# A change to a kernel

A Trainium2 kernel in Tile. Each change is traced through the code before it is run; then its result is given, and at the end why.

## The inputs

From the reference program:

~~~python
kernel_name = 'mk_macaron_d2_jaxref_r8_cc1d8a'
~~~

The reference program's inputs, by name, type and shape:

~~~text
L0_attn_in_features: float32 [8, 512, 128]
L0_attn_W_q: float32 [128, 128]
L0_attn_W_k: float32 [128, 128]
L0_attn_W_v: float32 [128, 128]
L0_attn_W_o: float32 [128, 128]
L0_ffn_router_w: float32 [128, 8]
L0_ffn_router_b: float32 [8]
L0_ffn_W1: float32 [8, 128, 512]
L0_ffn_b1: float32 [8, 512]
L0_ffn_W2: float32 [8, 512, 128]
L0_ffn_b2: float32 [8, 128]
L1_attn_rms_mix_w: float32 [128]
L1_attn_rms_ffn_w: float32 [128]
L1_attn_Wg: float32 [128, 128]
L1_attn_bg: float32 [128]
L1_attn_Wv: float32 [128, 128]
L1_attn_bv: float32 [128]
L1_attn_Wd: float32 [128, 128]
L1_attn_bd: float32 [128]
L1_attn_W_gate: float32 [384, 128]
L1_attn_W_up: float32 [384, 128]
L1_attn_W_out: float32 [128, 384]
L1_ffn_weight: float32 [128, 128]
L1_ffn_bias: float32 [128]
~~~

## The kernel

This version passes the check below. Parts that the changes do not touch are left out, as marked.

~~~python
from contextlib import ExitStack
from itertools import islice
import concourse.bass as bass
import concourse.tile as tile
from concourse import mybir
from concourse.bass import ts
from concourse._compat import with_exitstack
F32 = mybir.dt.float32
BF16 = mybir.dt.bfloat16
I32 = mybir.dt.int32
AF = mybir.ActivationFunctionType
ALU = mybir.AluOpType
AX = mybir.AxisListType
PSUM = bass.MemoryType.PSUM
P = 128
S = 512
NT = S // P
NE = 8
NFC = 4
NH, DK = 16, 8
NR = 4
# ... lines 22 to 28 stand in the diff
    return 2 * n * S // TW + NE - 1
NTX = tiles_of(SIZES[-1])
# ... lines 31 to 36 stand in the diff
C_TILE = C_TRI + P
C_RESET = {}
C_MASK = C_TILE + NTX * NE
for n in SIZES:
    C_RESET[n] = C_MASK
    C_MASK += NE * n * NT
# ... lines 43 to 57 stand in the diff
    tc: tile.TileContext,
    x: bass.AP,
    wexp: bass.AP,
    rw: bass.AP,
    rb: bass.AP,
    wattn: bass.AP,
    wmix: bass.AP,
    wout: bass.AP,
    vecs: bass.AP,
    bq: bass.AP,
    wq8: bass.AP,
    consts: bass.AP,
    rope: bass.AP,
    future: bass.AP,
    out: bass.AP,
):
    nc = tc.nc
    nb = x.shape[1] // S
    assert nb == 8
    scale = 1.0 / float(DK) ** 0.5
    cpool = ctx.enter_context(tc.tile_pool(name="const", bufs=1))
    xpool = ctx.enter_context(tc.tile_pool(name="xs", bufs=1))
    wk = ctx.enter_context(tc.tile_pool(name="wk", bufs=2))
    small = ctx.enter_context(tc.tile_pool(name="small", bufs=4))
    rt = ctx.enter_context(tc.tile_pool(name="rt", bufs=2))
    dram = ctx.enter_context(tc.tile_pool(name="dram", bufs=1, space=bass.MemoryType.DRAM))
    p_ps = ctx.enter_context(tc.tile_pool(name="p_ps", bufs=6, space=PSUM))
    p_sm = ctx.enter_context(tc.tile_pool(name="p_sm", bufs=2, space=PSUM))
    X = []
    for b in range(nb):
        xt = xpool.tile([P, NT, P], F32, tag=f"x{b}", name=f"x{b}")
        X.append(xt)
    def load_x(b):
        nc.sync.dma_start(
            out=X[b], in_=x[:, ts(b, S)].rearrange("p (t d) -> p t d", t=NT)
        )
    def const(name, ap, dtype=F32, eng=None):
        t = cpool.tile(list(ap.shape), dtype, tag=name, name=name)
        (eng or nc.sync).dma_start(out=t, in_=ap)
        return t
    ctx.enter_context(tc.manual_schedule())
    load_x(0)
    cst = const("cst", consts)
    load_x(1)
    rw_s = const("rw_s", rw)
    rb_s = cpool.tile([P, NE], F32, tag="rb_s", name="rb_s")
    nc.sync.dma_start(out=rb_s, in_=rb.partition_broadcast(P))
    load_x(2)
    ident = cst[:, C_ID : C_ID + P]
# ... lines 107 to 113 stand in the diff
    ones = cpool.tile([P, P], F32, tag="ones", name="ones")
    nc.gpsimd.memset(ones, 1.0)
    rows_in, rows_out = [], []
    for g in range(2):
        n = max(tiles_of(len(gs[g])) for gs in GROUPS.values()) * TW
        rows_in.append(dram.tile([n, P], F32, tag=f"rows_in{g}", name=f"rows_in{g}"))
        rows_out.append(dram.tile([n, P], F32, tag=f"rows_out{g}", name=f"rows_out{g}"))
    def clear_rows(g):
        n = rows_in[g].shape[0]
        nc.sync.dma_start(
            out=rows_in[g].rearrange("(n p) c -> p n c", p=P),
            in_=zero.unsqueeze(1).to_broadcast([P, n // P, P]),
        )
    clear_rows(0)
    for b in range(3, nb):
        load_x(b)
    def const_tile(name, ap, dtype=F32):
        return cpool.tile(list(ap.shape), dtype, tag=name, name=name)
    rest_of_consts = {}
    for name, ap, dtype in (
        ("rope", rope, F32), ("wattn", wattn, F32), ("future", future, F32),
        ("vec", vecs, F32), ("wq8", wq8, F32), ("wmix", wmix, F32), ("wout", wout, F32),
    ):
        rest_of_consts[name] = (const_tile(f"{name}_s", ap, dtype), ap)
# ... lines 138 to 150 stand in the diff
        vpad.append(cpool.tile([P, NT * NH, 32], F32, tag=f"vpad{k}", name=f"vpad{k}"))
    def clear_for_attention():
        for t in nstat:
            nc.gpsimd.memset(t, 0.0)
            yield
        for t in vpad:
            nc.gpsimd.memset(t, 0.0)
            yield
            nc.gpsimd.memset(t[:, :, DK : DK + 1], 1.0)
            yield
        nc.gpsimd.tensor_scalar_mul(half_bq, half_bq, 0.5)
        nc.gpsimd.tensor_scalar_mul(half_vec[:, 0:1], vec_s[:, V_BG : V_BG + 1], 0.5)
        nc.gpsimd.tensor_scalar_mul(half_vec[:, 1:2], vec_s[:, V_BD : V_BD + 1], 0.5)
        yield
    cos, sin = rope_s[:, 0:S], rope_s[:, S : 2 * S]
    wq_t, wqs_t, wk_t, wks_t, wv_t, wo_t = (wattn_s[:, ts(i, P)] for i in range(6))
    def bank(name):
        return p_ps.tile([P, S], F32, tag="ps", name=name)
    def wide(name, dtype=F32):
# ... lines 170 to 205 stand in the diff
        u = wk.tile([P, NT, P], F32, tag=tag, name=f"{tag}_{name}", bufs={"um": 5, "u": 2, "xn": 4}[tag])
        for t in range(NT):
            nc.scalar.activation(
                u[:, t, :], src[:, t, :], AF.Identity,
                scale=rs[:, t : t + 1], bias=nb_[:, t : t + 1],
            )
        return u
    def by_feature(src, name, scale=None, tag="uT"):
        tp = turned(src, name)
        ut = wk.tile([P, S], F32, tag=tag, name=f"uT_{name}")
        if scale is None:
            nc.scalar.copy(ut, tp)
        else:
            nc.scalar.activation(ut, tp, AF.Copy, scale=scale)
        return ut
    def bcast(t, n):
        return t.unsqueeze(2).to_broadcast([P, t.shape[1], n])
    def first_of_max(l, name):
        GT = l.shape[1]
        rank = expert_rank[:, 0:GT, :]
        m = rt.tile([P, GT], F32, tag="rt_m", name=f"m_{name}")
        nc.vector.tensor_reduce(m, l, AX.X, ALU.max)
        k = rt.tile([P, GT, NE], F32, tag="rt_k", name=f"k_{name}", bufs=1)
        nc.vector.tensor_tensor(k, l, bcast(m, NE), ALU.is_equal)
        nc.vector.tensor_tensor(k, k, rank, ALU.mult)
        km = rt.tile([P, GT], F32, tag="rt_km", name=f"km_{name}")
        nc.vector.tensor_reduce(km, k, AX.X, ALU.max)
        oh = rt.tile([P, GT, NE], F32, tag="rt_oh", name=f"oh_{name}")
        nc.vector.tensor_tensor(oh, rank, bcast(km, NE), ALU.is_equal)
# ... lines 235 to 238 left out
                ins.ins, o.ins.name,
                mybir.DependencyInfo(mybir.DependencyClass.Sync, mybir.DependencyReason.DATA),
                reason="rows",
            )
    def unordered(ins, key):
        tc.declare_no_dep(ins.ins, group=key, reason="rows of their own")
        tc.add_to_no_dep_group(key, ins.ins)
        return ins
    groups = {}
    done = set()
    def moe_front(s, g):
        name = f"{s}_{g}"
        bs = GROUPS[s][g]
# ... lines 252 to 278 stand in the diff
        yield
        both = rt.tile([P, GT, NE], F32, tag="rt_b", name=f"both_{name}", bufs=1)
        nc.vector.tensor_tensor(both, oh1, oh2, ALU.add)
        by_expert = both.rearrange("p t e -> p e t")
        pt = psum_row(f"pt_{name}")
        in_tile = pt[:, 0 : NE * GT].rearrange("p (e t) -> p e t", e=NE)
        of_tile = pt[:, NE * GT : 2 * NE * GT]
        nc.tensor.matmul(in_tile, before, by_expert, start=True, stop=True)
        nc.tensor.matmul(
            of_tile.rearrange("p (e t) -> p e t", e=NE), ones, by_expert, start=True, stop=True
        )
# ... lines 290 to 295 stand in the diff
        nt = rt.tile([P, NE], F32, tag="rt_nt", name=f"nt_{name}")
        big = 1.5 * 2.0**23
        nc.vector.tensor_scalar(
            nt, inc3[:, :, GT - 1], 1.0 / TW, 0.5 - 0.5 / TW, ALU.mult, ALU.add
        )
        nc.vector.tensor_scalar(nt, nt, big, big, ALU.add, ALU.subtract)
        ends = rt.tile([P, NE], F32, tag="rt_en", name=f"ends_{name}")
        nc.vector.tensor_tensor_scan(ends, ones[:, 0:NE], nt, 0.0, ALU.mult, ALU.add)
        base = rt.tile([P, NE], F32, tag="rt_ba", name=f"base_{name}")
        nc.vector.tensor_tensor(base, ends, nt, ALU.subtract)
        nc.vector.tensor_scalar_mul(base, base, float(TW))
        place = rt.tile([P, NE, GT], F32, tag="rt_pl", name=f"place_{name}", bufs=1)
        pl = place.rearrange("p e t -> p (e t)")
        nc.vector.tensor_tensor(pl, inc, of_tile, ALU.subtract)
        nc.vector.tensor_tensor(place, place, in_tile, ALU.add)
# ... lines 311 to 316 stand in the diff
            nc.vector.tensor_tensor(q, oh, place.rearrange("p e t -> p t e"), ALU.mult)
            qs = rt.tile([P, GT], F32, tag="rt_qs", name=f"qs{k}_{name}")
            nc.vector.tensor_reduce(qs, q, AX.X, ALU.add)
            nc.vector.tensor_copy(at[:, k, :], qs)
        te = rt.tile([P, NTL, NE], F32, tag="rt_te", name=f"te_{name}", bufs=1)
        nc.vector.tensor_tensor(
            te[0:1], tile_no[0:1, 0:NTL], ends[0:1].unsqueeze(1).to_broadcast([1, NTL, NE]), ALU.is_ge
        )
        tn = rt.tile([P, NTL], F32, tag="rt_tn", name=f"tn_{name}", bufs=1)
        nc.vector.tensor_reduce(tn[0:1], te[0:1], AX.X, ALU.add)
        eid = rt.tile([P, NTL], I32, tag="rt_ei", name=f"eid_{name}", bufs=2)
        nc.vector.tensor_scalar_min(eid[0:1], tn[0:1], NE - 1.0)
        g1 = rt.tile([P, 2, GT], F32, tag="rt_g1", name=f"g1_{name}", bufs=2)
        nc.vector.tensor_scalar_add(g1[:, 0, :], ex, 1.0)
        nc.vector.reciprocal(g1[:, 0, :], g1[:, 0, :])
        nc.vector.tensor_scalar_mul(g1[:, 0, :], g1[:, 0, :], 0.5)
# ... lines 333 to 338 stand in the diff
                    i = n * NT + t
                    ins = nc.gpsimd.indirect_dma_start(
                        out=rows_in[g][0 : NTL * TW, :],
                        out_offset=bass.IndirectOffsetOnAxis(ap=at[:, k, i : i + 1], axis=0),
                        in_=us[n][:, t, :], in_offset=None,
# ... lines 344 to 351 stand in the diff
        T = {}
        def load(i):
            name = f"{s}_{g}_{i}"
            e = nc.sync.value_load(state["eid"][0:1, i : i + 1], min_val=0, max_val=NE - 1)
            wx = wide(f"wx_{name}")
# ... lines 357 to 363 stand in the diff
            data_from(ins, state["scattered"])
            T[i] = dict(wx=wx, xs=xs, name=name)
        def rows_turned(i):
            t = T[i]
            xp = psum_row(f"xp_{t['name']}")
            for h in range(2):
                nc.tensor.transpose(xp[:, ts(h, P)], t["xs"][:, h, :], ident)
            t["xt"] = wk.tile([P, TW], F32, tag="xt", name=f"xt_{t['name']}", bufs=3)
            nc.vector.tensor_copy(t["xt"], xp[:, 0:TW])
        def first(i):
            t = T[i]
            wx = t["wx"]
            hs = wide(f"hs_{t['name']}")[:, 0 : NFC * TW].rearrange("p (f n) -> p f n", f=NFC)
            for half in range(2):
                hp = bank(f"hp{half}_{t['name']}").rearrange("p (f n) -> p f n", f=2)
# ... lines 379 to 384 left out
                for k in range(2):
# ... lines 386 to 389 left out
                    else:
                        nc.vector.tensor_scalar(
                            hs[:, fc, :], hp[:, k, :], bias, 0.0, ALU.add, ALU.max
                        )
            t["hs"] = hs
        def second(i):
            t = T.pop(i)
            wx = t["wx"]
            yp = bank(f"yp_{t['name']}")[:, 0:TW].rearrange("p (h d) -> p h d", h=2)
            for h in range(2):
                for fc in range(NFC):
                    nc.tensor.matmul(
                        yp[:, h, :], t["hs"][:, fc, ts(h, P)],
                        wx[:, E_W2 + fc * P : E_W2 + (fc + 1) * P],
                        start=(fc == 0), stop=(fc == NFC - 1),
                    )
            yo = wk.tile([P, 2, P], F32, tag="yo", name=f"yo_{t['name']}", bufs=3)
            nc.vector.tensor_tensor(
                yo, yp, wx[:, E_B2:E_B1].unsqueeze(1).to_broadcast([P, 2, P]), ALU.add
            )
# ... lines 410 to 428 stand in the diff
        at, gates = state["at"], state["gates"]
        NTL = tiles_of(len(GROUPS[s][g]))
        for n, b in enumerate(GROUPS[s][g]):
            ys = []
            for k in range(2):
                y = wk.tile([P, NT, P], F32, tag=f"y{k}", name=f"y{k}_{s}_{b}")
                for t in range(NT):
                    i = n * NT + t
                    ins = nc.gpsimd.indirect_dma_start(
                        out=y[:, t, :], out_offset=None,
                        in_=rows_out[g][0 : NTL * TW, :],
                        in_offset=bass.IndirectOffsetOnAxis(ap=at[:, k, i : i + 1], axis=0),
# ... lines 441 to 448 stand in the diff
                    nc.vector.scalar_tensor_tensor(
                        X[b][:, t, :], ys[k][:, t, :], gates[:, k, i : i + 1], X[b][:, t, :],
                        ALU.mult, ALU.add,
                    )
            done.add((s, b))
            yield
    def attention(bs, s):
        units = [(b, r) for b in bs for r in range(NR)]
        N = len(units)
        PIECES_A = [[(3, 0)], [(2, 0), (0, 3 * P)], [(1, 0)]]
        PIECES_C = [[(0, 0)], [(1, 0), (3, 3 * P)], [(2, 0)]]
        Q = {}
        U = {}
        def roped(b, ut, w_a, w_b, n):
            pa, pb = bank(f"pa_{n}_{b}"), bank(f"pb_{n}_{b}")
            nc.tensor.matmul(pa, w_a, ut, start=True, stop=True)
            nc.tensor.matmul(pb, w_b, ut, start=True, stop=True)
            ta = wk.tile([P, S], F32, tag=f"a{0 if n == 'q' else 1}", name=f"ta_{n}_{b}")
            nc.vector.tensor_tensor(ta, pa, cos, ALU.mult)
            tb = wk.tile([P, S], F32, tag="a2", name=f"tb_{n}_{b}")
            nc.vector.tensor_tensor(tb, pb, sin, ALU.mult)
            nc.gpsimd.tensor_tensor(ta, ta, tb, ALU.add)
            return ta
        def pre(b):
            mv = moments(X[b], f"{s}_{b}")
            rs = power(mv[:, :, 1], 1e-5, f"{s}_{b}")
            yield
            u = normed_act(X[b], mv, rs, f"{s}_{b}", tag="u")
# ... lines 477 to 483 left out
            vp = psum_row(f"vp_{b}")
            for t in range(NT):
                nc.tensor.matmul(
                    vp[:, ts(t, P)], ut[:, ts(t, P)], wv_t, start=True, stop=True
                )
            v = vpad[b % 2]
            nc.scalar.copy(v[:, :, 0:DK], vp.rearrange("p (a d) -> p a d", d=DK))
            hd = wk.tile([P, NT, P], F32, tag="a3", name=f"hd_{b}")
            Q[b] = dict(q=q, k=k, v=v, hd=hd)
            yield
        def masked(n):
            b, r = units[n]
            qm = wk.tile([P, S], F32, tag="qm", name=f"qm_{b}_{r}", bufs=3)
            nc.scalar.activation(qm, Q[b]["q"], AF.Copy, scale=cst[:, C_MASK + r : C_MASK + r + 1])
            ka = wk.tile([P, S], F32, tag="ka", name=f"ka_{b}_{r}", bufs=3)
            c = C_HEAD + 2 * r
            nc.gpsimd.tensor_scalar(
                ka, Q[b]["k"], cst[:, c : c + 1], cst[:, c + 1 : c + 2], ALU.mult, ALU.add
            )
            U[n] = dict(qm=qm, ka=ka, pms={})
        def scores(sc, h, stat, mov, m, lo, hi, at, stop):
            rows = slice(32 * h, 32 * h + 32)
            nc.tensor.matmul(
# ... lines 507 to 512 stand in the diff
            c = 32 * h + DK * ((r + 1) % NR)
            for i, at in PIECES_A[p]:
                scores(sc, h, U[n]["qm"], Q[b]["k"], i, 0, (i + 1) * P, at, True)
# ... lines 516 to 522 stand in the diff
        def shifted(n):
            b, r = units[n]
            st = turned(nstat[r], f"st_{b}_{r}")
            qa = wk.tile([P, S], F32, tag="qa", name=f"qa_{b}_{r}", bufs=3)
            nc.vector.tensor_tensor(qa, U[n]["qm"], st, ALU.add)
            U[n]["qa"] = qa
        def weights(n, p, h):
            b, r = units[n]
            sc = bank(f"sb_{b}_{r}_{p}_{h}")
            for m, at in PIECES_C[p]:
                scores(sc, h, U[n]["ka"], U[n]["qa"], m, m * P, S, at, True)
            pms = U[n]["pms"]
            if (p, h // 2) not in pms:
                pms[p, h // 2] = wide(f"pm_{b}_{r}_{p}_{h // 2}")[:, 0 : 2 * S].rearrange(
                    "p (k n) -> p k n", k=2
                )
            pm = pms[p, h // 2]
            w = S if p < 2 else 2 * P
            nc.scalar.activation(pm[:, h % 2, 0:w], sc[:, 0:w], AF.Exp, scale=scale)
            if h % 2 == 1:
                for _, at in PIECES_C[p]:
                    dg = pm[:, :, at : at + P]
                    nc.gpsimd.affine_select(
# ... lines 546 to 566 stand in the diff
            av4 = avt.rearrange("p (t j d) -> p t j d", t=NT, j=4)
            rd = small.tile([P, NT, 4, 1], F32, tag="rd", name=f"rd_{b}_{r}")
            nc.vector.reciprocal(rd, av4[:, :, :, DK : DK + 1])
            hd5 = Q[b]["hd"].rearrange("p t (j r d) -> p t j r d", j=4, r=NR)
            nc.vector.tensor_tensor(
                hd5[:, :, :, r, :], av4[:, :, :, 0:DK],
                rd.to_broadcast([P, NT, 4, DK]), ALU.mult,
            )
            del U[n]
        def post(b):
            ht = wk.tile([P, S], F32, tag="uT", name=f"ht_{b}")
            nc.scalar.copy(ht, turned(Q[b]["hd"], f"hd_{b}"))
            yield
            y = psum_row(f"y_{b}")
            for t in range(NT):
                nc.tensor.matmul(
                    y[:, ts(t, P)], ht[:, ts(t, P)], wo_t, start=True, stop=True
                )
            xb = X[b].rearrange("p t d -> p (t d)")
            nc.vector.tensor_tensor(xb, xb, y, ALU.add)
            del Q[b]
            done.add((1, b))
            yield
        for _ in pre(bs[0]):
            yield
        masked(0)
        side = []
        for t in range(-4, 3 * N + 6):
            if t >= 0 and t % 12 == 0 and t // 12 + 1 < len(bs):
                side.append(pre(bs[t // 12 + 1]))
            if (t + 6) % 3 == 0 and 0 < (t + 6) // 3 < N:
                masked((t + 6) // 3)
            a, c = t + 4, t
            for h in range(4):
                if a < 3 * N:
# ... lines 602 to 614 stand in the diff
                if next(g, side) is side:
                    side.remove(g)
            yield
        for g in side:
            for _ in g:
                yield
    def quantized(src, g, name):
        am = small.tile([P, 16], F32, tag="q_am", name=f"am_{name}")[:, 0:g]
        nc.vector.tensor_reduce(am, src, AX.X, ALU.max, apply_absolute_value=True)
        sc = small.tile([P, 16], F32, tag="q_sc", name=f"sc_{name}")[:, 0:g]
        nc.vector.tensor_scalar(sc, am, 1.0 / 7.5, 1e-30, ALU.mult, ALU.max)
        rs = small.tile([P, 16], F32, tag="q_rs", name=f"rs_{name}")[:, 0:g]
        nc.vector.reciprocal(rs, sc)
        nsc = small.tile([P, 16], F32, tag="q_ns", name=f"nsc_{name}")[:, 0:g]
        nc.vector.tensor_scalar_mul(nsc, sc, -1.0)
        def work(k, dtype=F32):
            t = wk.tile([P, 16, FB], dtype, tag=f"a{k}", name=f"q{k}_{name}")
            return t[:, 0:g, :]
        def along(t):
# ... lines 634 to 639 stand in the diff
        )
        nc.vector.tensor_scalar(iz, iz, 0x40000000, 0x01000000, ALU.min, ALU.add)
        nc.vector.tensor_scalar(iv, iz, -1.0, 0x7F000000, ALU.mult, ALU.add)
        z = iz.bitcast(F32)
        nc.vector.tensor_tensor(z, y, z, ALU.mult)
        r = work(3)
# ... lines 646 to 661 stand in the diff
        rs = power(mv[:, :, 1], 1e-5, name)
        yield
        u = normed_act(X[b], mv, rs, name, tag="um")
        nc.gpsimd.tensor_tensor(
# ... lines 666 to 681 stand in the diff
        mv = moments(X[b], f"m_{b}")
        rs = power(mv[:, :, 1], 1e-5, f"m_{b}")
        yield
        u = normed_act(X[b], mv, rs, f"m_{b}", tag="um")
        r2 = small.tile([P, NT], F32, tag="r2", name=f"r2_{b}")
# ... lines 687 to 708 stand in the diff
        nc.vector.tensor_tensor_scan(
# ... lines 710 to 717 stand in the diff
        nc.vector.tensor_tensor(r2, mv[:, :, 0], mv[:, :, 0], ALU.mult)
        nc.vector.tensor_tensor(r2, r2, mv[:, :, 1], ALU.add)
# ... lines 720 to 749 stand in the diff
        yield from fp6(b, 5)
        nc.sync.dma_start(
            out=out[:, ts(b, S)].rearrange("p (t d) -> p t d", t=NT), in_=X[b]
        )
# ... lines 754 to 797 stand in the diff
    theta = np.float32(10000.0) ** (-2.0 * np.arange(DK // 2, dtype=np.float32) / np.float32(DK))
    ang = pos[None, :] * theta.astype(np.float32)[:, None]
    p = np.arange(P)
    pair = (p % DK) // 2
    c = np.zeros((P, C_ALL), np.float32)
    sign = np.where(p % 2 == 0, -1, 1)[:, None]
    rope = np.concatenate([np.cos(ang)[pair], np.sin(ang)[pair] * sign], axis=1)
    c[:, C_ID : C_ID + P] = np.eye(P)
    c[:, C_WT : C_WT + GTX * NE] = np.tile(NE - np.arange(NE), GTX)
    c[:, C_TRI : C_TRI + P] = p[:, None] < p[None, :]
    for n, at in C_RESET.items():
        c[:, at : at + NE * n * NT] = np.arange(NE * n * NT) % (n * NT) != 0
    c[:, C_TILE : C_TILE + NTX * NE] = np.repeat(np.arange(NTX), NE)
    for r in range(NR):
        c[:, C_MASK + r] = (p % 32) // DK == r
        spare = p % 32 == DK * ((r + 1) % NR)
        c[:, C_HEAD + 2 * r] = ~spare
        c[:, C_HEAD + 2 * r + 1] = spare
    f = np.zeros((P, S), np.float32)
    f[:, S - P :] = np.where(p[None, :] > p[:, None], -(2.0**100), 0)
    return c, rope.astype(np.float32), f
def kernel(**inputs):
    import numpy as np
    import concourse.bacc as bacc
    from concourse.bass_utils import run_bass_kernel_spmd
# ... lines 823 to 826 left out
    wq, wk, wv, wo = (a[f"L0_attn_W_{n}"] for n in "qkvo")
# ... lines 828 to 835 left out
    given = {
        "x": x.reshape(nb, NT, P, P).transpose(2, 0, 1, 3).reshape(P, nb * S),
# ... lines 838 to 840 left out
        "wattn": np.concatenate([wq.T, wq[swap].T, wk.T, wk[swap].T, wv.T, wo.T], axis=1),
        "wmix": np.concatenate([a[n].T for n in mix], axis=1),
        "wout": a["L1_attn_W_out"].T.reshape(NGF, P, P).transpose(1, 0, 2),
        "vecs": np.stack([a[n] for n in vecs], axis=1),
        "bq": a["L1_ffn_bias"],
# ... lines 846 to 852 left out
    for name, v in given.items():
# ... lines 854 to 856 left out
        args.append(nc.dram_tensor(f"in_{name}", v.shape, dt, kind="ExternalInput").ap())
    args.append(nc.dram_tensor("out_x", (P, nb * S), F32, kind="ExternalOutput").ap())
# ... lines 859 to 862 left out
    return np.ascontiguousarray(y).reshape(nb, S, P)
~~~

## The check

Each version is built for the chip and then run in the instruction-level simulator with its race detector on. The run must end, and the outputs must be finite and agree with the reference within bounds. A version can fail by a data race, a semaphore race, a deadlock, NaN or inf, wrong values, a read of memory that it has not written, or a refusal by the build. The simulator fills memory that was never written with NaN and refuses most reads of bytes that still belong to an earlier tile. Tile gives a tile its slot at its first write; tiles of one tag take their slots in the order in which the code first writes them, while other ready work may be reordered; a deadlock over slots is found when the kernel is built.

## Change 1, to the kernel above

~~~diff
--- before.py
+++ after.py
@@ -22,7 +22,7 @@
 FB = 32
 NGF = 3
 TW = 256
-GROUPS = {0: [[0, 1, 2], [3, 4, 5, 6, 7]], 2: [[0, 1, 2, 3, 4], [5, 6, 7]]}
+GROUPS = {0: [[0, 1, 2], [3, 4, 5, 6, 7]], 2: [[0, 1, 2, 3], [4, 5, 6, 7]]}
 SIZES = sorted({len(g) for gs in GROUPS.values() for g in gs})
 GTX = SIZES[-1] * NT
 def tiles_of(n):
@@ -31,6 +31,7 @@
 E_W1, E_W2, E_B2, E_B1 = 0, NFC * P, 2 * NFC * P, 2 * NFC * P + P
 E_ALL = E_B1 + NFC
 NWIDE = 10
+AHEAD = 4
 C_ID = 0
 C_WT = C_ID + P
 C_TRI = C_WT + GTX * NE
@@ -43,15 +44,20 @@
 C_HEAD = C_MASK + NR
 C_ALL = C_HEAD + 2 * NR
 V_MIX, V_FFN, V_BG, V_BV, V_BD = range(5)
-def weave(*streams):
-    live = [[g, n, 0] for g, n in streams]
+def drive(main, *sides):
+    due = [0.0] * len(sides)
+    for _ in main:
+        for i, (g, rate) in enumerate(sides):
+            due[i] += rate
+            while due[i] >= 1.0:
+                due[i] -= 1.0
+                next(g, None)
+def finish(*gens):
+    live = list(gens)
     while live:
-        s = min(live, key=lambda v: v[2] / v[1])
-        try:
-            next(s[0])
-            s[2] += 1
-        except StopIteration:
-            live.remove(s)
+        for g in list(live):
+            if next(g, live) is live:
+                live.remove(g)
 @with_exitstack
 def kernel_body(
     ctx: ExitStack,
@@ -107,7 +113,7 @@
     expert_rank = cst[:, C_WT : C_WT + GTX * NE].rearrange("p (t e) -> p t e", e=NE)
     before = cst[:, C_TRI : C_TRI + P]
     tile_no = cst[:, C_TILE : C_TILE + NTX * NE].rearrange("p (i e) -> p i e", e=NE)
-    mhalf = cpool.tile([P, NT], F32, tag="mhalf", name="mhalf")
+    mhalf = cpool.tile([P, GTX], F32, tag="mhalf", name="mhalf")
     nc.gpsimd.memset(mhalf, -0.5)
     zero = cpool.tile([P, P], F32, tag="zero", name="zero")
     nc.gpsimd.memset(zero, 0.0)
@@ -138,13 +144,11 @@
     rope_s, wattn_s, future_s, vec_s, wq8_s, wmix_s, wout_s = (t for t, _ in rest_of_consts.values())
     half_bq = cpool.tile([P, P], F32, tag="half_bq", name="half_bq")
     half_vec = cpool.tile([P, 2], F32, tag="half_vec", name="half_vec")
-    def load_rest():
-        clear_rows(1)
-        for t, ap in rest_of_consts.values():
-            nc.sync.dma_start(out=t, in_=ap)
-        nc.sync.dma_start(out=half_bq, in_=bq.partition_broadcast(P))
+    clear_rows(1)
+    for t, ap in rest_of_consts.values():
+        nc.sync.dma_start(out=t, in_=ap)
+    nc.sync.dma_start(out=half_bq, in_=bq.partition_broadcast(P))
     nstat, vpad = [], []
-    seen = cpool.tile([P, S], F32, tag="seen", name="seen")
     for r in range(NR):
         nstat.append(cpool.tile([P, NT, P], F32, tag=f"nstat{r}", name=f"nstat{r}"))
     for k in range(2):
@@ -170,36 +174,25 @@
         return wk.tile([P, E_ALL], dtype, tag="wide", name=name, bufs=NWIDE)
     def psum_row(name):
         return p_sm.tile([P, S], F32, tag="sm", name=name)
-    def turned(src, name):
-        tp = psum_row(f"tp_{name}")
+    def turned(src, name, where=psum_row):
+        tp = where(f"tp_{name}")
         for t in range(NT):
             nc.tensor.transpose(tp[:, ts(t, P)], src[:, t, :], ident)
         return tp
     def power(v, eps, name):
         rs = small.tile([P, NT], F32, tag="rs", name=f"rs_{name}")
         nc.vector.tensor_scalar_add(rs, v, eps)
-        nc.gpsimd.tensor_tensor(rs, rs, mhalf, ALU.pow)
+        nc.gpsimd.tensor_tensor(rs, rs, mhalf[:, 0:NT], ALU.pow)
         return rs
-    def moments(src, name):
+    def moments(src, name, mv=None):
         st = small.tile([P, NT, nc.vector.BN_STATS_DIM], F32, tag="bst", name=f"st_{name}")
-        mv = small.tile([P, NT, nc.vector.BN_AGGR_DIM], F32, tag="bmv", name=f"mv_{name}")
+        if mv is None:
+            mv = small.tile([P, NT, nc.vector.BN_AGGR_DIM], F32, tag="bmv", name=f"mv_{name}")
         for t in range(NT):
             nc.vector.bn_stats(out=st[:, t, :], in_=src[:, t, :])
         for t in range(NT):
             nc.vector.bn_aggr(out=mv[:, t, :], in_=st[:, t, :])
         return mv
-    def normed(src, mv, rs, name, tag="u", bufs=2):
-        u = wk.tile([P, NT, P], F32, tag=tag, name=f"{tag}_{name}", bufs=bufs)
-        for t in range(NT):
-            nc.vector.tensor_scalar(
-                u[:, t, :], src[:, t, :], mv[:, t, 0:1], rs[:, t : t + 1],
-                ALU.subtract, ALU.mult,
-            )
-        return u
-    def layernorm(b, name, **kw):
-        mv = moments(X[b], name)
-        rs = power(mv[:, :, 1], 1e-5, name)
-        return normed(X[b], mv, rs, name, **kw)
     def normed_act(src, mv, rs, name, tag="u"):
         nb_ = small.tile([P, NT], F32, tag="nbias", name=f"nb_{tag}_{name}")
         nc.vector.scalar_tensor_tensor(nb_, mv[:, :, 0], -1.0, rs, ALU.mult, ALU.mult)
@@ -252,27 +245,55 @@
         GT, NTL = len(bs) * NT, tiles_of(len(bs))
         restart = cst[:, C_RESET[len(bs)] : C_RESET[len(bs)] + NE * GT]
         lg = rt.tile([P, GT, NE], F32, tag="rt_l", name=f"lg_{name}")
-        us = []
-        for n, b in enumerate(bs):
-            while s > 0 and (s - 1, b) not in done:
-                yield
-            mv = moments(X[b], f"{s}_{b}")
-            rs = power(mv[:, :, 1], 1e-5, f"{s}_{b}")
-            yield
+        us = {}
+        def scored(n, b, mv, rs):
             u = normed_act(X[b], mv, rs, f"{s}_{b}", tag="um")
+            us[n] = u
             yield
             ut = by_feature(u, f"{s}_{b}")
             yield
             lp = psum_row(f"lp_{s}_{b}")
             for t in range(NT):
                 nc.tensor.matmul(lp[:, ts(t, NE)], ut[:, ts(t, P)], rw_s, start=True, stop=True)
+            yield
             nc.vector.tensor_tensor(
                 lg[:, ts(n, NT), :], lp[:, 0 : NT * NE].rearrange("p (t e) -> p t e", e=NE),
                 rb_s.unsqueeze(1).to_broadcast([P, NT, NE]), ALU.add,
             )
-            us.append(u)
+            yield
+        live = []
+        def step():
+            for c in list(live):
+                if next(c, live) is live:
+                    live.remove(c)
+        if s == 0:
+            mvs = rt.tile([P, GT, nc.vector.BN_AGGR_DIM], F32, tag="rt_mv", name=f"mv_{name}")
+            for n, b in enumerate(bs):
+                moments(X[b], f"{s}_{b}", mvs[:, ts(n, NT), :])
+                yield
+            rss = rt.tile([P, GT], F32, tag="rt_rs", name=f"rs_{name}")
+            nc.vector.tensor_scalar_add(rss, mvs[:, :, 1], 1e-5)
+            nc.gpsimd.tensor_tensor(rss, rss, mhalf[:, 0:GT], ALU.pow)
+            yield
+        for n, b in enumerate(bs):
+            if s == 0:
+                mv, rs = mvs[:, ts(n, NT), :], rss[:, ts(n, NT)]
+            else:
+                while (s - 1, b) not in done:
+                    step()
+                    yield
+                mv = moments(X[b], f"{s}_{b}")
+                rs = power(mv[:, :, 1], 1e-5, f"{s}_{b}")
+                step()
+                yield
+            live.append(scored(n, b, mv, rs))
+            step()
+            yield
+        while live:
+            step()
             yield
         m1, oh1 = first_of_max(lg, f"a{name}")
+        yield
         l2 = rt.tile([P, GT, NE], F32, tag="rt_l", name=f"l2_{name}")
         nc.vector.scalar_tensor_tensor(l2, oh1, -3.0e38, lg, ALU.mult, ALU.add)
         m2, oh2 = first_of_max(l2, f"b{name}")
@@ -290,6 +311,7 @@
         ex = rt.tile([P, GT], F32, tag="rt_e", name=f"ex_{name}")
         nc.vector.tensor_tensor(ex, m2, m1, ALU.subtract)
         nc.scalar.activation(ex, ex, AF.Exp)
+        yield
         inc = rt.tile([P, NE * GT], F32, tag="rt_inc", name=f"inc_{name}", bufs=1)
         nc.vector.tensor_tensor_scan(inc, restart, of_tile, 0.0, ALU.mult, ALU.add)
         inc3 = inc.rearrange("p (e t) -> p e t", e=NE)
@@ -311,6 +333,7 @@
         nc.vector.tensor_tensor(
             place, place, base.unsqueeze(2).to_broadcast([P, NE, GT]), ALU.add
         )
+        yield
         at = rt.tile([P, 2, GT], I32, tag="rt_at", name=f"at_{name}", bufs=2)
         for k, oh in enumerate((oh1, oh2)):
             q = rt.tile([P, GT, NE], F32, tag="rt_q", name=f"q{k}_{name}", bufs=1)
@@ -333,6 +356,7 @@
         nc.vector.tensor_tensor(g1[:, 1, :], ex, g1[:, 0, :], ALU.mult)
         yield
         scattered = []
+        groups[s, g] = dict(at=at, gates=g1, eid=eid, scattered=scattered, stored=[])
         for n in range(len(bs)):
             for k in range(2):
                 for t in range(NT):
@@ -344,8 +368,8 @@
                         bounds_check=NTL * TW - 1, oob_is_err=False,
                     )
                     scattered.append(unordered(ins, f"out{name}"))
-                yield
-        groups[s, g] = dict(at=at, gates=g1, eid=eid, scattered=scattered, stored=[])
+                    if t % 2 == 1:
+                        yield
     def moe_tiles(s, g):
         NTL = tiles_of(len(GROUPS[s][g]))
         state = groups[s, g]
@@ -357,7 +381,7 @@
             nc.sync.dma_start(
                 out=wx, in_=wexp[bass.ds(e, 1), :, :].rearrange("o p c -> p (o c)")
             )
-            xs = wk.tile([P, 2, P], F32, tag="xs", name=f"xs_{name}", bufs=4)
+            xs = wk.tile([P, 2, P], F32, tag="xs", name=f"xs_{name}", bufs=AHEAD + 1)
             ins = nc.sync.dma_start(
                 out=xs, in_=rows_in[g][ts(i, TW), :].rearrange("(h p) c -> p h c", p=P)
             )
@@ -410,19 +434,19 @@
             state["stored"].append(nc.sync.dma_start(
                 out=rows_out[g][ts(i, TW), :].rearrange("(h p) c -> p h c", p=P), in_=yo
             ))
-        for i in range(3):
+        for i in range(AHEAD):
             load(i)
+        yield
         rows_turned(0)
-        yield
         for i in range(NTL + 1):
             if i < NTL:
                 first(i)
             if i + 1 < NTL:
                 rows_turned(i + 1)
+            if i + AHEAD < NTL:
+                load(i + AHEAD)
             if i >= 1:
                 second(i - 1)
-            if i + 3 < NTL:
-                load(i + 3)
             yield
     def moe_combine(s, g):
         state = groups.pop((s, g))
@@ -441,8 +465,9 @@
                         bounds_check=NTL * TW - 1, oob_is_err=False,
                     )
                     data_from(ins, state["stored"])
+                    if t % 2 == 1:
+                        yield
                 ys.append(y)
-                yield
             for k in range(2):
                 for t in range(NT):
                     i = n * NT + t
@@ -507,6 +532,8 @@
                 sc[:, at : at + hi - lo], stat[rows, ts(m, P)], mov[rows, lo:hi],
                 start=True, stop=stop,
             )
+        def seen(w):
+            return wk.tile([P, S], F32, tag="seen", name="seen", bufs=3)[:, 0:w]
         def maxima(n, p, h):
             b, r = units[n]
             sc = bank(f"sa_{b}_{r}_{p}_{h}")
@@ -516,7 +543,7 @@
             for i, at in PIECES_A[p]:
                 w = (i + 1) * P
                 nc.vector.tensor_tensor_reduce(
-                    out=seen[:, 0:w], in0=sc[:, at : at + w], in1=future_s[:, S - w : S],
+                    out=seen(w), in0=sc[:, at : at + w], in1=future_s[:, S - w : S],
                     scale=-1.0, scalar=3.0e38, op0=ALU.add, op1=ALU.min,
                     accum_out=nstat[r][:, i, c : c + 1],
                 )
@@ -546,21 +573,23 @@
                         out=dg, in_=dg, pattern=[[0, 2], [1, P]],
                         compare_op=ALU.is_ge, fill=0.0, base=0, channel_multiplier=-1,
                     )
-        def values(n):
+        def values(n, p, i):
             b, r = units[n]
-            av = psum_row(f"av_{b}_{r}")
-            for p in range(3):
-                for m, at in PIECES_C[p]:
-                    for j in range(4):
-                        nc.tensor.matmul(
-                            av[32 * j : 32 * j + 32, m * P :],
-                            Q[b]["v"][:, m * NH + NR * j + r, :],
-                            U[n]["pms"][p, j // 2][:, j % 2, at : at + S - m * P],
-                            start=(m == 0), stop=(m == 2),
-                        )
-            avs = wk.tile([P, NT, P], F32, tag="a4", name=f"avs_{b}_{r}")
-            nc.scalar.copy(avs.rearrange("p t d -> p (t d)"), av)
-            U[n]["avs"] = avs
+            m, at = PIECES_C[p][i]
+            if m == 0:
+                U[n]["av"] = psum_row(f"av_{b}_{r}")
+            av = U[n]["av"]
+            for j in range(4):
+                nc.tensor.matmul(
+                    av[32 * j : 32 * j + 32, m * P :],
+                    Q[b]["v"][:, m * NH + NR * j + r, :],
+                    U[n]["pms"][p, j // 2][:, j % 2, at : at + S - m * P],
+                    start=(m == 0), stop=(m == 2),
+                )
+            if m == 2:
+                avs = wk.tile([P, NT, P], F32, tag="a4", name=f"avs_{b}_{r}")
+                nc.scalar.copy(avs.rearrange("p t d -> p (t d)"), av)
+                U[n]["avs"] = avs
         def divided(n):
             b, r = units[n]
             avt = turned(U[n]["avs"], f"avt_{b}_{r}")
@@ -602,13 +631,13 @@
                     maxima(a // 3, a % 3, h)
                 if 0 <= c < 3 * N:
                     weights(c // 3, c % 3, (h + 2) % 4)
+                if t >= 3 and t % 3 == 0 and (t - 3) // 3 < N:
+                    values((t - 3) // 3, *((0, 0), (1, 0), (1, 1), (2, 0))[h])
                 if h == 1:
                     if (t + 1) % 3 == 0 and 0 <= (t + 1) // 3 < N:
                         shifted((t + 1) // 3)
                     if t >= 4 and (t - 4) % 3 == 0 and (t - 4) // 3 < N:
                         divided((t - 4) // 3)
-            if t >= 3 and t % 3 == 0 and (t - 3) // 3 < N:
-                values((t - 3) // 3)
             if t >= 14 and (t - 2) % 12 == 0:
                 side.append(post(bs[(t - 2) // 12 - 1]))
             for g in list(side):
@@ -634,6 +663,7 @@
             return t.unsqueeze(2).to_broadcast([P, g, FB])
         y = work(0)
         nc.gpsimd.tensor_tensor(y, src, along(rs), ALU.mult)
+        yield
         iz, iv = work(1, I32), work(2, I32)
         nc.vector.tensor_scalar(
             iz, y.bitcast(I32), 0x7F800000, 0x7F800000, ALU.bitwise_xor, ALU.bitwise_and
@@ -646,16 +676,19 @@
         big = 1.5 * 2.0**23
         nc.vector.tensor_scalar(r, z, big, big, ALU.add, ALU.subtract)
         nc.gpsimd.tensor_tensor(z, r, z, ALU.subtract)
+        yield
         nc.vector.scalar_tensor_tensor(r, z, 0.5, r, ALU.is_ge, ALU.subtract)
         nc.vector.tensor_tensor(r, r, iv.bitcast(F32), ALU.mult)
         nc.gpsimd.tensor_tensor(y, r, along(nsc), ALU.mult)
+        yield
         return y
     wd_t = cpool.tile([P, P], F32, tag="wd_t", name="wd_t")
     def fp6_weight():
-        wd = quantized(wq8_s.rearrange("p (g k) -> p g k", k=FB), P // FB, "w")
+        wd = yield from quantized(wq8_s.rearrange("p (g k) -> p g k", k=FB), P // FB, "w")
         wdp = psum_row("wdp")
         nc.tensor.transpose(wdp[:, 0:P], wd.rearrange("p g k -> p (g k)"), ident)
         nc.scalar.copy(wd_t, wdp[:, 0:P])
+        yield
     def fp6(b, s):
         name = f"{s}_{b}"
         mv = moments(X[b], name)
@@ -666,16 +699,15 @@
             X[b], X[b], half_bq.unsqueeze(1).to_broadcast([P, NT, P]), ALU.add
         )
         yield
-        xd = quantized(u.rearrange("p t (g k) -> p (t g) k", k=FB), S // FB, name)
-        yield
+        xd = yield from quantized(u.rearrange("p t (g k) -> p (t g) k", k=FB), S // FB, name)
         xt = by_feature(xd.rearrange("p (t g) k -> p t (g k)", t=NT), f"xd_{name}")
         yield
-        yp = psum_row(f"yp_{name}")
+        yp = bank(f"yp_{name}")
         for t in range(NT):
             nc.tensor.matmul(yp[:, ts(t, P)], xt[:, ts(t, P)], wd_t, start=True, stop=True)
+        yield
         xb = X[b].rearrange("p t d -> p (t d)")
         nc.vector.scalar_tensor_tensor(xb, yp, 0.5, xb, ALU.mult, ALU.add)
-        yield
     def vec(i):
         return vec_s[:, i : i + 1]
     def mix(b):
@@ -687,22 +719,22 @@
         nc.vector.tensor_tensor(r2, rs, rs, ALU.mult)
         nc.vector.tensor_tensor(r2, r2, mv[:, :, 1], ALU.mult)
         rr = power(r2, 1e-6, f"ma_{b}")
+        yield
         nc.vector.tensor_tensor(rr, rr, rs, ALU.mult)
-        yield
         xn = normed_act(X[b], mv, rr, f"m_{b}", tag="xn")
         yield
         xnt = by_feature(xn, f"xn_{b}", scale=vec(V_MIX))
         yield
         def gate(i, bias, half, n):
-            pg = psum_row(f"pg{n}_{b}")
+            pg = bank(f"pg{n}_{b}")
             nc.tensor.matmul(pg, wmix_s[:, ts(i, P)], xnt, start=True, stop=True)
             t = wk.tile([P, S], F32, tag=("qm", "ka", "qa")[i], name=f"gt{n}_{b}", bufs=3)
             nc.scalar.activation(t, pg, AF.Tanh, bias=bias, scale=half)
             return t
         d = gate(2, half_vec[:, 1:2], 0.5, "d")
         g = gate(0, half_vec[:, 0:1], 0.5, "g")
-        yield
         vv = gate(1, vec(V_BV), 1.0, "v")
+        yield
         nc.vector.tensor_scalar(d, d, 0.499, 0.5, ALU.mult, ALU.add)
         nc.vector.scalar_tensor_tensor(g, g, 1.0, vv, ALU.add, ALU.mult)
         h = wk.tile([P, NT, P], F32, tag="ka", name=f"scan_{b}", bufs=3)
@@ -710,8 +742,10 @@
             h.rearrange("p t d -> p (t d)"), d, g, 0.0, ALU.mult, ALU.add
         )
         yield
+        ht = turned(h, f"h_{b}", bank)
+        yield
         uf = u.rearrange("p t d -> p (t d)")
-        nc.vector.scalar_tensor_tensor(uf, turned(h, f"h_{b}"), 0.5, uf, ALU.mult, ALU.add)
+        nc.vector.scalar_tensor_tensor(uf, ht, 0.5, uf, ALU.mult, ALU.add)
         nc.gpsimd.tensor_tensor(X[b], X[b], u, ALU.add)
         mv = moments(u, f"f_{b}")
         r2 = small.tile([P, NT], F32, tag="r2", name=f"r2f_{b}")
@@ -720,30 +754,34 @@
         rr = power(r2, 1e-6, f"mb_{b}")
         yield
         xf = wk.tile([P, NT, P], F32, tag="xn", name=f"xf_{b}", bufs=4)
-        nc.vector.tensor_tensor(xf, u, bcast(rr, P), ALU.mult)
+        for t in range(NT):
+            nc.scalar.activation(xf[:, t, :], u[:, t, :], AF.Copy, scale=rr[:, t : t + 1])
         yield
         xft = by_feature(xf, f"xf_{b}", scale=vec(V_FFN), tag="u")
         yield
-        sgs = []
-        for f in range(NGF):
-            pg, pu = bank(f"gt_{b}_{f}"), bank(f"up_{b}_{f}")
-            nc.tensor.matmul(pg, wmix_s[:, ts(3 + f, P)], xft, start=True, stop=True)
-            nc.tensor.matmul(pu, wmix_s[:, ts(6 + f, P)], xft, start=True, stop=True)
-            sg = wk.tile([P, S], F32, tag=("qm", "ka", "qa")[f], name=f"silu_{b}_{f}", bufs=3)
-            nc.scalar.activation(sg, pg, AF.Silu)
-            nc.vector.tensor_tensor(sg, sg, pu, ALU.mult)
-            sgs.append(sg)
-            yield
-        yo = psum_row(f"yo_{b}")
+        sgs, pus = [], []
+        for f in range(NGF + 1):
+            if f > 0:
+                nc.vector.tensor_tensor(sgs[f - 1], sgs[f - 1], pus[f - 1], ALU.mult)
+            if f < NGF:
+                pg, pu = bank(f"gt_{b}_{f}"), bank(f"up_{b}_{f}")
+                nc.tensor.matmul(pg, wmix_s[:, ts(3 + f, P)], xft, start=True, stop=True)
+                nc.tensor.matmul(pu, wmix_s[:, ts(6 + f, P)], xft, start=True, stop=True)
+                sg = wk.tile([P, S], F32, tag=("qm", "ka", "qa")[f], name=f"silu_{b}_{f}", bufs=3)
+                nc.scalar.activation(sg, pg, AF.Silu)
+                sgs.append(sg)
+                pus.append(pu)
+            yield
+        yo = bank(f"yo_{b}")
         for t in range(NT):
             for f in range(NGF):
                 nc.tensor.matmul(
                     yo[:, ts(t, P)], sgs[f][:, ts(t, P)], wout_s[:, f, :],
                     start=(f == 0), stop=(f == NGF - 1),
                 )
+        yield
         xb = X[b].rearrange("p t d -> p (t d)")
         nc.vector.tensor_tensor(xb, xb, yo, ALU.add)
-        yield
     def tail(b):
         yield from fp6(b, 3)
         yield from mix(b)
@@ -754,44 +792,38 @@
     def tails(bs):
         pend = list(bs)
         live = []
-        step = 6
+        step = 8
         while pend or live:
-            if pend and len(live) < 4 and step >= 6 and (2, pend[0]) in done:
+            if pend and len(live) < 4 and step >= 8 and (2, pend[0]) in done:
                 live.append(tail(pend.pop(0)))
                 step = 0
             for g in list(live):
-                try:
-                    next(g)
-                except StopIteration:
+                if next(g, live) is live:
                     live.remove(g)
             step += 1
             yield
-    def then(*gens):
-        for g in gens:
-            yield from g
-    def front(s, g):
-        return moe_front(s, g), 5 * len(GROUPS[s][g]) + 2
-    def tiles(s, g):
-        return moe_tiles(s, g), tiles_of(len(GROUPS[s][g])) + 3
-    def comb(s, g):
-        return moe_combine(s, g), 3 * len(GROUPS[s][g])
-    first_tiles = moe_tiles(0, 0)
-    weave(front(0, 0))
-    next(first_tiles)
-    load_rest()
-    weave((first_tiles, 20), front(0, 1))
+    front = moe_front(0, 0)
+    for _ in front:
+        if (0, 0) in groups:
+            break
+    second_front = moe_front(0, 1)
+    finish(front, islice(second_front, 12))
     attend = attention(list(range(nb)), 1)
-    weave(
-        tiles(0, 1),
-        (then(moe_combine(0, 0), clear_for_attention(), islice(attend, 8)), 27),
-    )
-    fp6_weight()
-    weave((islice(attend, 60), 60), comb(0, 1))
-    weave((attend, 52), (moe_front(2, 0), 52))
-    weave(tiles(2, 0), front(2, 1))
+    drive(moe_tiles(0, 0), (second_front, 2.0), (clear_for_attention(), 0.5))
+    for _ in second_front:
+        pass
+    early = moe_combine(0, 0)
+    drive(moe_tiles(0, 1), (early, 1.0), (fp6_weight(), 0.3))
+    late = moe_combine(0, 1)
+    third = moe_front(2, 0)
+    drive(attend, (late, 1.0), (third, 1.0))
+    fourth = moe_front(2, 1)
+    drive(moe_tiles(2, 0), (third, 2.0), (fourth, 2.0))
+    for _ in fourth:
+        pass
     rest = tails(GROUPS[2][0] + GROUPS[2][1])
-    weave(tiles(2, 1), (moe_combine(2, 0), 30), (islice(rest, 16), 16))
-    weave((moe_combine(2, 1), 12), (rest, 40))
+    drive(moe_tiles(2, 1), (moe_combine(2, 0), 2.0), (rest, 1.0))
+    drive(rest, (moe_combine(2, 1), 1.5))
 def _constants():
     import numpy as np
     pos = np.minimum(np.arange(S), 255).astype(np.float32)
~~~

### Trace

1. The hunks in order.
- GROUPS[2] becomes 4+4, so SIZES is {3,4,5}.
- AHEAD=4; `weave` becomes `drive`/`finish`.
- mhalf is [P,GTX]. The constant DMAs move to the top. `seen` leaves the const pool for tag "seen" in wk, bufs 3.
- `turned` takes a pool; `normed` goes; `moments` takes an mv.
- `moe_front` runs a `scored` pipeline (um, uT, sm), with tags rt_mv and rt_rs. `groups` is set before the scatters.
- xs gets AHEAD+1 slots; load precedes second.
- The combine yields more often. `values` is split by piece.
- `quantized`, `fp6` and `mix` get more yields, and several psum_row become bank.
- The tail stagger is 8. The final driver is rewritten.

2. Does the new size break a shape? `C_RESET` is built from SIZES, so key 4 exists with 128 columns. rows_in[0] has tiles_of(4) = 2\*4\*2+7 = 23 tiles, rows_in[1] has 27, and pt uses 2\*8\*20 = 320 of 512 columns. All fit.

3. Space per partition, by the printed shapes, small tiles rounded to 32 bytes.
- const: cst has 128+160+128+216+384+12 = 1028 columns, 4112 bytes. With rope 4096, wattn 3072, future 2048, wmix 4608, wout 1536, nstat 8192, vpad 16384 and the rest, about 46780.
- X: 16384. wide: 4624\*10 = 46240.
- Other wk: um 10240, u 4096, xn 8192, uT 4096, xt 3072, xs 5120, yo 3072, y0/y1 8192, a0–a4 20480, qm/ka/qa 18432, seen 6144; sum 91136.
- small about 2176, rt about 9120.

Total about 211836. The Trainium skill's SBUF page gives 224 minus 16, about 208 KiB, which is 212992. It fits, narrowly. PSUM is 6+2 banks, unchanged.

4. Does tag um (5 slots) jam at `finish(front, islice(second_front, 12))`? Group (0,0) holds three um tiles, read by 8 scatters each, that is 4 yields each. The front breaks after its first scatter yield, so before call j of second_front it has made 1+j yields. Calls 1–5 are moments and call 6 is rss. Calls 7 and 8 write um 4 and 5. Call 9 writes um 6: 10 yields done, so n=0 is released at 4. Call 10 needs n=1 (8 yields; 11 done). Call 11 needs n=2, all 12 yields; exactly 12 are done. Every freeing scatter is already in program order before the write, so it closes.

5. `scored` on sm (2 slots) and uT (2). One step goes oldest first: lg add frees lp(k-3), lp(k-2) is written, then tp/uT(k-1), then um(k). After call 12 lp3 is outstanding. The first main yield of moe_tiles(0,0) comes before rows_turned(0), and two side calls follow: lg3 with lp4, then lg4. So no lp is open when xp is first written. Later pt is held over the new `yield` after `ex`, and with xp that makes two slots, which is the limit but legal.

6. Are all scatters listed before a load copies the list in `data_from(ins, state["scattered"])`? For (0,0), `finish` exhausts the front. For (0,1), `for _ in second_front` drains it. For (2,0), third must end inside `drive(attend, ...)`. post(b3) is appended at t=50 and adds done at t=51. Third then needs M, A, bf, lp, lg, the routing yields and 16 scatter yields, about 30, while attend runs to t=101. It ends near t=78. For (2,1), fourth is drained. Closed.

7. Do the readers of X follow the combine? early needs 5 yields per block, 15 in all, against 29 main yields. late finishes b3 at main step 5 and b7 at 25, while `pre` of b3 is appended at t=24. Tails test `(2, pend[0]) in done`. Correct order.

8. Side work with fractional rates: clear_for_attention has 9 yields, and 21 main yields at 0.5 give 10 calls, so the half_bq scaling is issued. fp6_weight has 4 yields and 29\*0.3 gives 8 calls, so wd_t is written. half_bq and vec_s are loaded by the DMAs now at the top, before those reads.

9. moe_tiles slots. At load(i+4) the live wides are wx i-1..i+4 (6) and hs i-1, i (2): 8 of 10. xs before that load holds i+2 and i+3, so 3 of 5 after it. The load stands before store(i-1) on the sync queue but needs only a slot that second(i-2) or earlier freed. No cycle.

10. `values`. At t=3n+3 the four calls give m = 0, 1, 3, 2, the old order. m=0 has start and covers all columns of its quadrant; the page on PSUM says first_mm clears the bank over the quadrants written, and each j owns one quadrant, so later pieces accumulate. The weights of unit n ended at t=3n+2, so pms holds all six tiles. av is copied at h=3, before any other sm tile in that t: shifted falls at t%3=2, divided at t%3=1, and sides run after the h loop. An lp of third plus av is two slots. Wides: 6+2, at most 8.

11. `seen(w)` yields a tile that is written and never read, as the old buffer was. Its slot is free once the write ends. It holds nothing later code needs.

12. Tails: count segments of one tail. 1 mv/rs, 2 um, 3–5 quantized, 6 uT, 7 bank, 8 X and mv, 9 um, 10 xn, 11 uT, 12 gates, 13 scan, 14 ht, 15 X, 16 xf, 17 "u", 18–21 silu, 22 yo, 23 X and mv, 24–30 fp6. Four live tails sit at phases k, k+8, k+16, k+24, oldest stepped first.
- a0: segments 3–6 against 25–28 of the oldest: 2 of 2.
- ka at k=5: silu1 (21), and vv, then h (13): 2 of 3; 22 frees one before 14.
- rs at k=1: rs and rr of 9, rs of 1: 3 of 4.
- um: never above 3. uT: one at a time. xn: at most 2.
- ps at k=6: yo and ht held across one main trip, whose hp0, hp1, yp need at most 3 more: 5 of 6. At k=4 one pu plus gate banks consumed in the same segment.

All counts stay within bufs, a0 exactly at them.

13. New operands: rss and mvs are slices [P,4] and [P,4,2], written by the batch pow and bn_aggr before `scored` reads them. The gpsimd pow touches SBUF only. `AF.Copy` with a [P,1] scale is the form that `masked` uses. bank results are read by ScalarE and VectorE only, which the PSUM page allows.

14. at, gates and eid have 2 slots: (0,0) and (0,1), then (2,0) written near t=60 after late ended, then (2,1). Never three.

15. Weighing: no fault is certain. The tightest places are the SBUF total and the um rotation of step 4; the riskiest new access is the eighth um write, closed by `if t % 2 == 1: yield`, which puts all 24 scatters before it. The forecast is a pass, with the narrow space margin as the remaining doubt.

Verdict before the run: it passes the check (chance of passing: 83 in 100).

### Result

The version passed the check. It also gave the right result on a Trainium2 chip.

## Why change 1 passed

A near version deadlocked:

~~~text
DeadlockException: Deadlock detected!
Tile tp_xd_3_2_11217 (needed by I-11218, InstMatmult from kernel.py::180) is waiting for a slot of tag 'sm' of pool 'p_sm' (bufs=2); all of that tag's slots are held by tp_h_1_11212, yo_0_11199.
If the tiles on a line above must be live at the same time, raise bufs= for their tag or give some of them another tag.
  line 891, in kernel: with tile.TileContext(nc) as tc:
~~~

From that version to this one:

~~~diff
--- before.py
+++ after.py
@@ -175,6 +175,6 @@
     def psum_row(name):
         return p_sm.tile([P, S], F32, tag="sm", name=name)
-    def turned(src, name):
-        tp = psum_row(f"tp_{name}")
+    def turned(src, name, where=psum_row):
+        tp = where(f"tp_{name}")
         for t in range(NT):
             nc.tensor.transpose(tp[:, ts(t, P)], src[:, t, :], ident)
@@ -703,5 +703,5 @@
         xt = by_feature(xd.rearrange("p (t g) k -> p t (g k)", t=NT), f"xd_{name}")
         yield
-        yp = psum_row(f"yp_{name}")
+        yp = bank(f"yp_{name}")
         for t in range(NT):
             nc.tensor.matmul(yp[:, ts(t, P)], xt[:, ts(t, P)], wd_t, start=True, stop=True)
@@ -743,5 +743,5 @@
         )
         yield
-        ht = turned(h, f"h_{b}")
+        ht = turned(h, f"h_{b}", bank)
         yield
         uf = u.rearrange("p t d -> p (t d)")
@@ -773,5 +773,5 @@
                 pus.append(pu)
             yield
-        yo = psum_row(f"yo_{b}")
+        yo = bank(f"yo_{b}")
         for t in range(NT):
             for f in range(NGF):
~~~

The weakest place is the rotation of `sm`, which has two slots (`p_sm`, `bufs=2`), in `tails`. A new tail starts every 8 rounds and older tails step first. Counting yields, a tail writes `tp_xd` in segment 6, `ht` in 14 and `yo` in 22. So in one round the tails of blocks 0, 1 and 2 write `yo`, `ht` and the transpose of `xd`. The new `yield` after `ht` and after the `yo` matmuls puts the reads, `scalar_tensor_tensor(uf, ht, ...)` and `tensor_tensor(xb, xb, yo, ...)`, one round later.

In the near version all three came from `psum_row`. The message names exactly them: `tp_xd_3_2` waits, `tp_h_1` and `yo_0` hold both slots, and their readers are written after the waiting tile's first write. The slot rule comes from the check's description: tiles of one tag get slots in code order; and `tc.manual_schedule()` keeps each engine's instructions in the order written, so the matmuls of the next trip's `second(22)` stay behind it on TensorE, and those readers, on VectorE, stay behind the add that reads that `yp`.

Here `ht = turned(h, f"h_{b}", bank)` and `yo = bank(f"yo_{b}")` move both to `ps`, which has six. In that round `sm` serves only `tp_xd`, copied out within its segment. Block 0 is done at the third yield of `moe_tiles(2, 1)`, so the round falls after trip 22 of its 23 tiles, and neither that trip nor the next runs `rows_turned`. The next trip runs only `second(22)`, so in `ps` the two held banks and its `yp` make three; step 12's five is an upper bound.

The trace in hindsight. The forecast was right. Step 12 decided it: "yo and ht held across one main trip" puts the pair in `ps` at the same round, k=6, in which the near version deadlocked. It did not state the matching `sm` count, and step 15 ranked the space total and the um rotation as the tightest places instead. One false count: step 12, "uT: one at a time"; at k=4 the oldest tail writes `uT` in segment 28 before the tail in segment 12 reads its `xnt`, so two of two are live. The pass settles step 3's space doubt and step 4's um doubt, as far as the build goes.

To carry over. When yields are added between a PSUM tile's write and its read in staggered generators, list every tile of that tag written in the same round or in the main trip next to it, and count those whose reader comes a round later and those still unread from the round before, plus one slot for a tile that is read at once, against `bufs`.
